# A change to a kernel

A Trainium2 kernel in raw Bass. Each change is traced through the code before it is run; then its result is given, and at the end why.

## The inputs

From the reference program:

~~~python
kernel_name = 'mk_gnn_preln_d1_gnn_r32_4bff94'
_drawn_inputs = setup_inputs
def setup_inputs(seed: int=0):
    np.random.seed(seed)
    _w = jnp.asarray
    def _rec_inputs():
        import jax
        import jax.numpy as jnp
        _gk = jax.random.key(seed)
        x = -1.686e-05 + 1 * jax.random.normal(jax.random.fold_in(_gk, 1), (3125, 160), jnp.float32)
        _s = jax.random.randint(jax.random.fold_in(_gk, 2), (25000,), 0, 3125, jnp.int32)
        _d = jax.random.randint(jax.random.fold_in(_gk, 3), (25000,), 0, 3125, jnp.int32)
        _loop = jnp.arange(3125, dtype=jnp.int32)
        src = jnp.concatenate([_s, _d, _loop])
        dst = jnp.concatenate([_d, _s, _loop])
        _o = jnp.argsort(dst, stable=True)
        src = src[_o]
        dst = dst[_o]
        edge_attr_4 = -0.000107899 + 1.00008 * jax.random.normal(jax.random.fold_in(_gk, 11), (53125, 4), jnp.float32)
        edge_attr_8 = jax.random.uniform(jax.random.fold_in(_gk, 12), (53125, 8), jnp.float32, 0.0, 1)
        return (x, src, dst, edge_attr_4, edge_attr_8)
    x, src, dst, edge_attr_4, edge_attr_8 = _rec_inputs()
    def _L0_gnn_setup():
        import jax, jax.numpy as jnp
        import numpy as np
        N = 50000
        E = 25000
        MUL0 = 64
        MUL1 = 32
        NB = 8
        HID = 64
        WNUM = MUL0 + MUL0 + MUL1 + MUL1
        D_IN = MUL0 + 3 * MUL1
        AVG_DEG = E / N
        key = jax.random.key(seed)
        ks = jax.random.split(key, 16)
        p = lambda i, s: jax.random.normal(ks[i], s, jnp.float32)
        return {'node_features': p(0, (N, D_IN)), 'edge_sh': p(1, (E, 4)), 'edge_embed': jax.random.uniform(ks[2], (E, NB), jnp.float32), 'W1_s': p(3, (MUL0, MUL0)), 'W1_v': p(4, (MUL1, MUL1)), 'fc_w1': p(5, (NB, HID)), 'fc_b1': jnp.zeros((HID,), jnp.float32), 'fc_w2': p(6, (HID, WNUM)) * 0.1, 'fc_b2': jnp.zeros((WNUM,), jnp.float32), 'W2_s': p(7, (96, 96)), 'W2_v': p(8, (96, MUL1)), 'Wsc_s': p(9, (MUL0, 96)), 'Wsc_v': p(10, (MUL1, MUL1)), 'edge_index': jax.random.randint(ks[11], (2, E), 0, N)}
    _L0_gnn_all = _L0_gnn_setup()
    _L0_gnn_in = {k: v for k, v in _L0_gnn_all.items() if k in ('W1_s', 'W1_v', 'fc_w1', 'fc_b1', 'fc_w2', 'fc_b2', 'W2_s', 'W2_v', 'Wsc_s', 'Wsc_v')}
    del _L0_gnn_all
    return {'x': x, 'src': src, 'dst': dst, 'edge_attr_4': edge_attr_4, 'edge_attr_8': edge_attr_8, 'L0_gnn_W1_s': _L0_gnn_in['W1_s'], 'L0_gnn_W1_v': _L0_gnn_in['W1_v'], 'L0_gnn_fc_w1': _L0_gnn_in['fc_w1'], 'L0_gnn_fc_b1': _L0_gnn_in['fc_b1'], 'L0_gnn_fc_w2': _L0_gnn_in['fc_w2'], 'L0_gnn_fc_b2': _L0_gnn_in['fc_b2'], 'L0_gnn_W2_s': _L0_gnn_in['W2_s'], 'L0_gnn_W2_v': _L0_gnn_in['W2_v'], 'L0_gnn_Wsc_s': _L0_gnn_in['Wsc_s'], 'L0_gnn_Wsc_v': _L0_gnn_in['Wsc_v']}
def setup_inputs(seed=0):
    import zlib
    import numpy as np
    out = dict(_drawn_inputs(seed))
    spreads = {'L0_gnn_fc_b1': (0.0, 0.1), 'L0_gnn_fc_b2': (0.0, 0.1)}
    factors = {}
    for name, (base, spread) in spreads.items():
        noise = np.random.default_rng([zlib.crc32(name.encode()), seed]).standard_normal(out[name].shape)
        drawn = base * np.exp(spread * noise) if base else spread * noise
        out[name] = jnp.asarray(drawn.astype(out[name].dtype))
    for name, factor in factors.items():
        out[name] = (out[name] * factor).astype(out[name].dtype)
    return out
~~~

## The kernel

This version passes the check below.

~~~python
from contextlib import ExitStack
import concourse.bass as bass
from concourse import mybir
F32 = mybir.dt.float32
I32 = mybir.dt.int32
ALU = mybir.AluOpType
ACT = mybir.ActivationFunctionType
AX = mybir.AxisListType
N = 3125
E = 53125
D = 160
S0, V0, NC = 64, 32, 3
VD = V0 * NC
NB, HID, WN = 8, 64, 192
TE = 128
QT = 4
NQ = -(-E // (TE * QT))
NT = NQ * QT
EP = NT * TE
SLOTS = 4
NI = NQ // SLOTS
WIN = 16
AC = 4
NTN = 125
NN = N // NTN
G = 5
NG = NN // G
PW = 96 + D + VD
LAG = 3
EPS = 1e-5
WARM = 11
assert NI * SLOTS == NQ and NN * NTN == N and NG * G == NN
def build(nc, x, src_t, dst_t, dst_q, sh_t, emb_t, w1s, w1v, fc1, fb1, fc2, fb2, w2s, w2v, wscs, wscv, out):
    ctx = ExitStack()
    with ctx:
        def sb(name, shape, dt=F32):
            return ctx.enter_context(nc.sbuf_tensor(name, shape, dt))
        def sem(name):
            return ctx.enter_context(nc.semaphore(name))
        x_sb = sb("x_sb", [NTN, NN, D])
        h_sb = sb("h_sb", [NTN, NN, D])
        prod_flat = sb("prod_flat", [NTN, NN * PW + 2 * (96 + D) - PW])
        prod = prod_flat[:, 0:NN * PW].rearrange("p (t w) -> p t w", w=PW)
        wo0 = sb("wo0", [128, 160])
        wo1 = sb("wo1", [128, WN])
        wo2 = sb("wo2", [128, V0])
        fc1_sb = sb("fc1_sb", [128, HID])
        emb = sb("emb", [128, SLOTS, QT * TE])
        fb1_sb = sb("fb1_sb", [HID, 1])
        fc2_sb = sb("fc2_sb", [128, WN])
        src_sb = sb("src_sb", [128, NT + (SLOTS - 1) * QT], I32)
        dstrel = sb("dstrel", [128, NT + QT])
        sh_sb = sb("sh_sb", [128, NT + QT, 4])
        iota = sb("iota", [128, WIN, 4])
        base = sb("base", [1, NT])
        base_i = sb("base_i", [1, NT], I32)
        widest_i = sb("widest_i", [1, 1], I32)
        agg = sb("agg", [128, (N + WIN) * AC])
        ps = ctx.enter_context(nc.psum_tensor("ps", [128, 8, 512], F32))
        table = nc.dram_tensor("table", [N, D], F32, kind="Internal").ap()
        dmin_d = nc.dram_tensor("dmin_d", [NQ, QT], F32, kind="Internal").ap()
        spread_d = nc.dram_tensor("spread_d", [NQ, QT], F32, kind="Internal").ap()
        agg_v = agg[:, 0:N * AC].rearrange("p (n c) -> p n c", c=AC)
        xv = x.rearrange("(t p) d -> p t d", p=NTN)
        tablev = table.rearrange("(t p) d -> p t d", p=NTN)
        outv = out.rearrange("(t p) d -> t p d", p=NTN)
        def vec(ap):
            return ap.rearrange("p (m c) -> p c m", c=NC)
        hid = sb("hid", [128, 2, QT * TE])
        tmp = ctx.enter_context(ExitStack())
        def sbt(name, shape, dt=F32):
            return tmp.enter_context(nc.sbuf_tensor(name, shape, dt))
        ident = sbt("ident", [128, 128])
        stats = sbt("stats", [NTN, NN, 6])
        meanvar = sbt("meanvar", [NTN, NN, 2])
        rstd = sbt("rstd", [NTN, NN])
        nmr = sbt("nmr", [NTN, NN])
        eps = sbt("eps", [NTN, 1])
        hT = sbt("hT", [VD, 4, 2, NTN])
        w_s = sbt("w_s", [VD, 96 + S0])
        w_v = sbt("w_v", [VD, 2, NC, V0])
        w_v_in = sbt("w_v_in", [VD, 2, V0])
        own_c = sbt("own_c", [VD, NC])
        dst_sb = sbt("dst_sb", [128, NT], I32)
        minb = sbt("minb", [128, NT])
        dq = sbt("dq", [NQ, QT, TE], I32)
        dmin = sbt("dmin", [NQ, QT])
        dmax = sbt("dmax", [NQ, QT])
        spread = sbt("spread", [NQ, QT])
        spreadrow = sbt("spreadrow", [1, NT])
        widest = sbt("widest", [1, 1])
        s_x = [sem(f"s_x{g}") for g in range(NG)]
        s_idx, s_dq, s_wn, s_wo, s_oz = (sem("s_" + n) for n in ("idx", "dq", "wn", "wo", "oz"))
        s_eps, s_ident, s_iota, s_agg = (sem("s_" + n) for n in ("eps", "ident", "iota", "agg"))
        s_stat, s_std, s_rstd, s_h, s_hT, s_hTsb = (sem("s_" + n) for n in ("stat", "std", "rstd", "h", "hT", "hTsb"))
        s_prod, s_sb, s_tabw, s_scaled, s_dve = (
            sem("s_" + n) for n in ("prod", "sb", "tabw", "scaled", "dve"))
        s_mm, s_mmout, s_mmb, s_spread = (sem("s_" + n) for n in ("mm", "mmout", "mmb", "spread"))
        node_loads = [
            (w_s[0:S0, 0:96], wscs), (w_s[0:S0, 96:160], w1s),
            (w_v_in[:, 0, :], w1v.unsqueeze(1).broadcast_to([V0, NC, V0])),
            (w_v_in[:, 1, :], wscv.unsqueeze(1).broadcast_to([V0, NC, V0])),
        ]
        other_loads = [
            (fc1_sb[0:NB, :], fc1), (fb1_sb[:, :], fb1), (fc2_sb[0:HID, :], fc2), (fc2_sb[HID:HID + 1, :], fb2),
            (wo0[0:64, 0:96], w2s[0:S0, :]), (wo0[64:96, 96:128], w2v[S0:96, :]), (wo0[96:128, 128:160], w2v[S0:96, :]),
            (wo1[0:32, 160:192], w2v[S0:96, :]), (wo1[32:64, 0:96], w2s[S0:96, :]), (wo1[64:128, 96:128], w2v[0:S0, :]),
            (wo2[64:128, :], w2v[0:S0, :]),
        ]
        def hT_ps(t):
            return ps[0:VD, t % 4, 0:2 * NTN].rearrange("p (a n) -> p a n", a=2)
        def prod_ps(t):
            return ps[0:NTN, 4 + t % 4, 0:PW]
        with nc.Block() as block:
            @block.sync
            def _(sp):
                for g in range(NG):
                    sp.dma_start(x_sb[:, g * G:g * G + G, :], xv[:, g * G:g * G + G, :]).then_inc(s_x[g], 16)
                    if g == 0:
                        sp.dma_start(dq[:, :, :], dst_q).then_inc(s_dq, 16)
                sp.dma_start(dst_sb[:, :], dst_t).then_inc(s_idx, 16)
                sp.wait_ge(s_mm, 1)
                sp.dma_start(dmin_d, dmin[:, :]).then_inc(s_mmout, 16)
                sp.dma_start(spread_d, spread[:, :]).then_inc(s_mmout, 16)
                sp.wait_ge(s_mmout, 32)
                flat = dmin_d.rearrange("q t -> (q t)").unsqueeze(0)
                sp.dma_start(minb[:, :], flat.broadcast_to([128, NT])).then_inc(s_mmb, 16)
                sp.dma_start(base[:, :], flat).then_inc(s_mmb, 16)
                sp.dma_start(spreadrow[:, :], spread_d.rearrange("q t -> (q t)").unsqueeze(0)).then_inc(s_mmb, 16)
                sp.dma_start(src_sb[:, 0:NT], src_t).then_inc(s_idx, 16)
                sp.dma_start(sh_sb[:, :, :], sh_t).then_inc(s_idx, 16)
                sp.wait_ge(s_oz, 1)
                for dst, w in other_loads:
                    sp.dma_start(dst, w).then_inc(s_wo, 16)
                for g in range(NG):
                    sp.wait_ge(s_sb, g * G + G)
                    sp.dma_start(tablev[:, g * G:g * G + G, :],
                                 prod[:, g * G:g * G + G, 96:96 + D]).then_inc(s_tabw, 16)
                sp.wait_ge(s_tabw, 16 * NG)
            @block.gpsimd
            def _(pool):
                nc.gpsimd.memset(ident[:, :], 0.0).then_inc(s_ident, 1)
                pool.wait_ge(s_ident, 1)
                nc.gpsimd.affine_select(out=ident[:, :], in_=ident[:, :], compare_op=ALU.not_equal, fill=1.0, base=0,
                                        pattern=[[-1, 128]], channel_multiplier=1).then_inc(s_ident, 1)
                nc.gpsimd.memset(fc1_sb[:, :], 0.0)
                nc.gpsimd.memset(fc2_sb[:, :], 0.0)
                nc.gpsimd.memset(wo0[:, :], 0.0)
                nc.gpsimd.memset(wo1[:, :], 0.0)
                nc.gpsimd.memset(wo2[:, :], 0.0).then_inc(s_oz, 1)
                nc.gpsimd.memset(src_sb[:, NT:], 0)
                nc.gpsimd.memset(dstrel[:, NT:], 0.0)
                nc.gpsimd.iota(iota[:, :, :], pattern=[[1, WIN], [0, 4]], base=0, channel_multiplier=0,
                               allow_small_or_imprecise_dtypes=True).then_inc(s_iota, 1)
                nc.gpsimd.memset(hid[:, :, :], 0.0).then_inc(s_agg, 1)
                nc.gpsimd.memset(emb[:, :, :], 0.0).then_inc(s_agg, 1)
                nc.gpsimd.memset(agg[:, :], 0.0).then_inc(s_agg, 1)
                pool.wait_ge(s_agg, 3)
                nc.gpsimd.memset(hid[HID:HID + 1, :, :], 1.0).then_inc(s_agg, 1)
                pool.wait_ge(s_iota, 1)
                pool.wait_ge(s_agg, 4)
            @block.scalar
            def _(act):
                def std(g):
                    act.wait_ge(s_stat, g + 1)
                    sl = slice(g * G, g * G + G)
                    nc.scalar.activation(rstd[:, sl], meanvar[:, sl, 1], ACT.Sqrt, bias=eps[:, 0:1]).then_inc(s_std, 1)
                def products(t):
                    act.wait_ge(s_prod, t + 1)
                    nc.scalar.copy(prod[:, t, :], prod_ps(t)).then_inc(s_sb, 1)
                for dst, w in node_loads:
                    act.dma_start(dst, w).then_inc(s_wn, 16)
                act.wait_ge(s_eps, 1)
                std(0)
                for g in range(NG):
                    if g + 1 < NG:
                        std(g + 1)
                    act.wait_ge(s_rstd, g + 1)
                    for t in range(g * G, g * G + G):
                        nc.scalar.activation(h_sb[:, t, :], x_sb[:, t, :], ACT.Relu, bias=nmr[:, t:t + 1],
                                             scale=rstd[:, t:t + 1]).then_inc(s_h, 1)
                        if t >= LAG:
                            products(t - LAG)
                for t in range(NN - LAG, NN):
                    products(t)
            @block.vector
            def _(dve):
                chain = [0]
                def link(ins):
                    chain[0] += 1
                    ins.then_inc(s_dve, 1)
                    dve.wait_ge(s_dve, chain[0])
                def statistics(g):
                    dve.wait_ge(s_x[g], 16)
                    for t in range(g * G, g * G + G):
                        ins = nc.vector.bn_stats(stats[:, t, :], x_sb[:, t, :])
                    link(ins)
                    for t in range(g * G, g * G + G):
                        ins = nc.vector.bn_aggr(meanvar[:, t, :], stats[:, t, :])
                    ins.then_inc(s_stat, 1)
                def h_columns(t):
                    dve.wait_ge(s_hT, t + 1)
                    if t >= 4:
                        dve.wait_ge(s_prod, t - 3)
                    nc.vector.tensor_copy(hT[:, t % 4, :, :], hT_ps(t)).then_inc(s_hTsb, 1)
                nc.vector.memset(eps[:, :], EPS).then_inc(s_eps, 1)
                nc.vector.memset(ps[64:96, 0:4, 0:2 * NTN], 0.0).then_inc(s_eps, 1)
                nc.vector.memset(w_s[S0:VD, :], 0.0)
                statistics(0)
                dve.wait_ge(s_dq, 16)
                nc.vector.tensor_reduce(dmin[:, :], dq[:, :, :], AX.X, ALU.min)
                link(nc.vector.tensor_reduce(dmax[:, :], dq[:, :, :], AX.X, ALU.max))
                nc.vector.tensor_tensor(spread[:, :], dmax[:, :], dmin[:, :], ALU.subtract).then_inc(s_mm, 1)
                a, b, c = S0 ** -0.5, V0 ** -0.5, (2.0 / 96.0) ** 0.5
                def output_weights():
                    dve.wait_ge(s_wo, 16 * len(other_loads))
                    for ap, k in ((wo0[:, :], c), (wo1[:, 96:192], c), (wo1[:, 0:96], c * 3.0 ** -0.5), (wo2[:, :], c)):
                        nc.vector.tensor_scalar_mul(ap, ap, k)
                def windows():
                    dve.wait_ge(s_idx, 48)
                    dve.wait_ge(s_mmb, 48)
                    link(nc.vector.scalar_tensor_tensor(dstrel[:, 0:NT], dst_sb[:, :], float(WIN), minb[:, :],
                                                        ALU.add, ALU.subtract))
                    nc.vector.tensor_scalar_add(base[:, :], base[:, :], -float(WIN))
                    link(nc.vector.tensor_reduce(widest[:, :], spreadrow[:, :], AX.X, ALU.max))
                    nc.vector.tensor_scalar_add(widest_i[:, :], widest[:, :], 1.0).then_inc(s_spread, 1)
                    dve.wait_ge(s_spread, 1)
                for g in range(NG):
                    sl = slice(g * G, g * G + G)
                    if g + 1 < NG:
                        statistics(g + 1)
                    dve.wait_ge(s_std, g + 1)
                    link(nc.vector.reciprocal(rstd[:, sl], rstd[:, sl]))
                    nc.vector.scalar_tensor_tensor(nmr[:, sl], meanvar[:, sl, 0], -1.0, rstd[:, sl],
                                                   ALU.mult, ALU.mult).then_inc(s_rstd, 1)
                    if g == 0:
                        dve.wait_ge(s_ident, 2)
                        link(nc.vector.tensor_reduce(own_c[:, :], ident[0:VD, 0:VD].rearrange("p (m c) -> p c m", c=NC),
                                                     AX.X, ALU.add))
                        link(nc.vector.tensor_scalar_mul(own_c[:, :], own_c[:, :], b))
                        dve.wait_ge(s_wn, 16 * len(node_loads))
                        nc.vector.tensor_scalar_mul(w_s[0:S0, :], w_s[0:S0, :], a)
                        for k in range(2):
                            ins = nc.vector.tensor_tensor(
                                w_v[:, k, :, :], w_v_in[:, k, :].unsqueeze(1).broadcast_to([VD, NC, V0]),
                                own_c[:, :].unsqueeze(2).broadcast_to([VD, NC, V0]), ALU.mult)
                        ins.then_inc(s_scaled, 1)
                    for t in range(g * G, g * G + G):
                        if t >= LAG:
                            h_columns(t - LAG)
                for t in range(NN - LAG, NN):
                    h_columns(t)
                windows()
                output_weights()
            @block.tensor
            def _(pe):
                pe.wait_ge(s_ident, 2)
                pe.wait_ge(s_eps, 2)
                for t in range(NN + 1):
                    if t < NN:
                        pe.wait_ge(s_h, t + 1)
                        if t >= 4:
                            pe.wait_ge(s_hTsb, t - 3)
                        nc.tensor.transpose(hT_ps(t)[0:S0, 0, :], h_sb[:, t, 0:S0], ident[0:NTN, 0:NTN])
                        nc.tensor.transpose(hT_ps(t)[:, 1, :], h_sb[:, t, S0:D],
                                            ident[0:NTN, 0:NTN]).then_inc(s_hT, 1)
                    if t >= 1:
                        u = t - 1
                        if u == 0:
                            pe.wait_ge(s_scaled, 1)
                        pe.wait_ge(s_hTsb, u + 1)
                        if u >= 4:
                            pe.wait_ge(s_sb, u - 3)
                        nc.tensor.matmul(prod_ps(u)[:, 0:160], hT[:, u % 4, 0, :], w_s[:, :],
                                         start=True, stop=True)
                        nc.tensor.matmul(prod_ps(u)[:, 160:352], hT[:, u % 4, 1, :], w_v.rearrange("p a c k -> p (a c k)"),
                                         start=True, stop=True).then_inc(s_prod, 1)
        tmp.close()
        idx = sb("idx", [128, SLOTS, QT], I32)
        gath = sb("gath", [128, SLOTS, QT, D])
        P = sb("P", [128, 2, QT, 2 * D])
        S = sb("S", [128, 2, QT, WIN, 4])
        total = sb("total", [NTN, 4, WN])
        gates = sb("gates", [NTN, 4, V0])
        res = sb("res", [NTN, 4, D])
        p_emb = [sem(f"p_emb{u}") for u in range(SLOTS)]
        p_gath = [sem(f"p_gath{u}") for u in range(SLOTS)]
        p_idx, p_hidps, p_hid, p_w, p_prod, p_S, p_out, p_agg, p_win = (
            sem("p_" + n) for n in ("idx", "hidps", "hid", "w", "prod", "S", "out", "agg", "win"))
        pass_sems = p_emb + p_gath + [p_idx, p_hidps, p_hid, p_w, p_prod, p_S, p_out, p_agg, p_win]
        def hid_ps(u):
            return ps[0:HID, u % 2, :]
        def w_ps(u):
            return ps[:, 2 + 2 * (u % 2):4 + 2 * (u % 2), :].rearrange("p b (j w) -> p (b j) w", j=2)
        def out_ps(u):
            return ps[:, 6 + u % 2, 0:QT * WIN * AC].rearrange("p (j n c) -> p j n c", j=QT, c=AC)
        end = nc.values_load(widest_i[0:1, 0:1], min_val=1, max_val=N,
                             skip_runtime_bounds_check_because="dst lies in [0, N)")
        def passes():
            with nc.Block() as block:
                @block.sync
                def _(sp):
                    def step(i, u):
                        q = i * SLOTS + u
                        if not (isinstance(i, int) and i == 0):
                            sp.wait_ge(p_hidps, q - SLOTS + 1)
                        sp.dma_start(emb[0:NB, u, :],
                                     emb_t[:, bass.ds(q * (QT * TE), QT * TE)]).then_inc(p_emb[u], 16)
                    for u in range(SLOTS):
                        step(0, u)
                    with sp.Fori(1, NI) as i:
                        for u in range(SLOTS):
                            step(i, u)
                @block.gpsimd
                def _(pool):
                    def step(i, u):
                        q = i * SLOTS + u
                        if not (isinstance(i, int) and i == 0):
                            pool.wait_ge(p_prod, q - SLOTS + 1)
                        pool.wait_ge(p_idx, q + 1)
                        nc.gpsimd.nop(nofuse=True)
                        for j in range(QT):
                            nc.gpsimd.indirect_dma_start(
                                gath[:, u, j, :], None, table,
                                bass.IndirectOffsetOnAxis(ap=idx[:, u, j:j + 1], axis=0)).then_inc(p_gath[u], 16)
                    for u in range(SLOTS):
                        step(0, u)
                    with pool.Fori(1, NI) as i:
                        for u in range(SLOTS):
                            step(i, u)
                @block.scalar
                def _(act):
                    def indices(q, u):
                        nc.scalar.copy(idx[:, u, :], src_sb[:, bass.ds(q * QT, QT)]).then_inc(p_idx, 1)
                    def step(i, u):
                        q = i * SLOTS + u
                        act.wait_ge(p_hidps, q + 1)
                        if not (isinstance(i, int) and q < 2):
                            act.wait_ge(p_w, q - 1)
                        nc.scalar.activation(hid[0:HID, u % 2, :], hid_ps(u), ACT.Silu, bias=fb1_sb[:, 0:1]).then_inc(p_hid, 1)
                        if not (isinstance(i, int) and q < 1):
                            act.wait_ge(p_prod, q)
                        indices(q + SLOTS - 1, (u + SLOTS - 1) % SLOTS)
                    for u in range(SLOTS - 1):
                        indices(u, u)
                    for u in range(SLOTS):
                        step(0, u)
                    with act.Fori(1, NI) as i:
                        for u in range(SLOTS):
                            step(i, u)
                @block.vector
                def _(dve):
                    nc.vector.memset(ps[:, 6:8, 0:QT * WIN * AC], 0.0)
                    nc.vector.tensor_scalar_add(dstrel[:, 0:NT], dstrel[:, 0:NT], -float(WIN))
                    nc.vector.tensor_scalar(base[:, :], base[:, :], float(WIN), float(N - 1),
                                            ALU.add, ALU.min).then_inc(p_win, 1)
                    dve.wait_ge(p_win, 1)
                    nc.vector.tensor_scalar_mul(base_i[:, :], base[:, :], float(AC)).then_inc(p_win, 1)
                    dve.wait_ge(p_win, 2)
                    def selector(q, u, j):
                        t = q * QT + j
                        return nc.vector.scalar_tensor_tensor(
                            S[:, u % 2, j, :, :], iota[:, :, :], dstrel[:, bass.ds(t, 1)],
                            sh_sb[:, bass.ds(t, 1), :].broadcast_to([128, WIN, 4]), ALU.is_equal, ALU.mult)
                    def products(i, q, u):
                        dve.wait_ge(p_gath[u], (i + 1) * (16 * QT))
                        dve.wait_ge(p_w, q + 1)
                        w, g = w_ps(u), gath[:, u, :, :]
                        xs = g[:, :, 0:S0].unsqueeze(2).broadcast_to([128, QT, 2, S0])
                        xvec = g[:, :, S0:D].rearrange("p j (c m) -> p j c m", c=NC)
                        pu = P[:, u % 2, :, :]
                        nc.vector.tensor_tensor(pu[:, :, 0:128].rearrange("p j (a m) -> p j a m", a=2),
                                                w[:, :, 0:128].rearrange("p j (a m) -> p j a m", a=2), xs, ALU.mult)
                        for a in range(2):
                            lo = 128 + VD * a
                            wv = w[:, :, 128 + V0 * a:128 + V0 * (a + 1)].unsqueeze(2).broadcast_to([128, QT, NC, V0])
                            ins = nc.vector.tensor_tensor(
                                pu[:, :, lo:lo + VD].rearrange("p j (c m) -> p j c m", c=NC), wv, xvec, ALU.mult)
                        ins.then_inc(p_prod, 1)
                    def add_windows(q, u, more=True):
                        _, cols = nc.values_load_multi_w_load_instructions(
                            base_i[0:1, bass.ds(q * QT, QT)], engines=[mybir.EngineType.DVE], min_val=0,
                            max_val=(N - 1) * AC, skip_runtime_bounds_check_because="base is clamped to [0, N)")
                        dve.wait_ge(p_out, q + 1)
                        for j in range(QT):
                            if more:
                                selector(q + 2, u, j).then_inc(p_S, 1)
                            if not (isinstance(q, int) and q == 0 and j == 0):
                                dve.wait_ge(p_agg, q * QT + j)
                            a = agg[:, bass.ds(cols[j], WIN * AC)]
                            nc.vector.tensor_tensor(a, ps[:, 6 + u % 2, j * WIN * AC:(j + 1) * WIN * AC], a,
                                                    ALU.add).then_inc(p_agg, 1)
                    def step(i, u):
                        q = i * SLOTS + u
                        if isinstance(i, int) and u < 2:
                            for j in range(QT):
                                selector(q, u, j).then_inc(p_S, 1)
                        else:
                            add_windows(q - 2, u)
                        products(i, q, u)
                    for u in range(SLOTS):
                        step(0, u)
                    with dve.Fori(1, NI) as i:
                        for u in range(SLOTS):
                            step(i, u)
                    add_windows(NQ - 2, 0, more=False)
                    add_windows(NQ - 1, 1, more=False)
                    dve.wait_ge(p_agg, NT)
                @block.tensor
                def _(pe):
                    def hidden(i, q, u):
                        pe.wait_ge(p_emb[u], (i + 1) * 16)
                        if not (isinstance(q, int) and q < 2):
                            pe.wait_ge(p_hid, q - 1)
                        nc.tensor.matmul(hid_ps(u), fc1_sb[:, :], emb[:, u, :], start=True,
                                         stop=True).then_inc(p_hidps, 1)
                    def weights(q, u):
                        pe.wait_ge(p_hid, q + 1)
                        if not (isinstance(q, int) and q < 2):
                            pe.wait_ge(p_prod, q - 1)
                        for j in range(QT):
                            ins = nc.tensor.matmul(w_ps(u)[:, j, 0:WN], hid[:, u % 2, j * TE:(j + 1) * TE],
                                                   fc2_sb[:, :], start=True, stop=True)
                        ins.then_inc(p_w, 1)
                    def put(oj, b, c, n, w, sj):
                        nc.tensor.matmul(oj[32 * b:32 * b + 32, :, c:c + n], w, sj[:, :, c:c + n],
                                         start=True, stop=True, tile_position=(0, 32 * b))
                    def scatter(q, u):
                        pe.wait_ge(p_prod, q + 1)
                        pe.wait_ge(p_S, q * QT + QT)
                        if not (isinstance(q, int) and q < 2):
                            pe.wait_ge(p_agg, q * QT - QT)
                        for j in range(QT):
                            pj, sj, oj = P[:, u % 2, j, :], S[:, u % 2, j, :, :], out_ps(u)[:, j, :, :]
                            vs, vv = pj[:, 128:128 + VD], pj[:, 128 + VD:128 + 2 * VD]
                            for b in range(2):
                                put(oj, b, 0, 1, pj[:, 32 * b:32 * b + 32], sj)
                            for b in range(2, 4):
                                put(oj, b, 1, 3, pj[:, 32 * b:32 * b + 32], sj)
                            for b in (2, 3):
                                put(oj, b, 0, 1, vs[:, 32 * (b - 2):32 * (b - 1)], sj)
                            nc.tensor.matmul(oj[0:32, :, 1], vs[:, 64:96], sj[:, :, 0], start=True, stop=True,
                                             tile_position=(0, 0))
                            for c in range(NC):
                                ins = nc.tensor.matmul(oj[32:64, :, 1], vv[:, V0 * c:V0 * (c + 1)], sj[:, :, 1 + c],
                                                       start=(c == 0), stop=(c == NC - 1), tile_position=(0, 32))
                        ins.then_inc(p_out, 1)
                    def step(i, u):
                        q = i * SLOTS + u
                        first = isinstance(i, int) and i == 0
                        hidden(i, q, u)
                        if not (first and u < 1):
                            weights(q - 1, u - 1)
                        if not (first and u < 2):
                            scatter(q - 2, u)
                    for _ in range(WARM):
                        nc.tensor.matmul(w_ps(0)[:, 0, 0:WN], fc2_sb[:, 0:128], fc2_sb[:, :], start=True, stop=True)
                    for u in range(SLOTS):
                        step(0, u)
                    with pe.Fori(1, NI) as i:
                        for u in range(SLOTS):
                            step(i, u)
                    weights(NQ - 1, SLOTS - 1)
                    scatter(NQ - 2, 0)
                    scatter(NQ - 1, 1)
                    for _ in range(WARM):
                        nc.tensor.matmul(w_ps(0)[:, 0, 0:WN], fc2_sb[:, 0:128], fc2_sb[:, :], start=True, stop=True)
            nums = [s.num for s in pass_sems]
            assert max(nums) - min(nums) + 1 == len(nums)
            nc.gpsimd.sem_clear(range(min(nums), max(nums) + 1))
            nc.all_engine_barrier()
        with nc.Fori(0, end, WIN):
            passes()
        e_ps, e_act, e_tot, e_res, e_xh, e_gate = (sem("e_" + n) for n in ("ps", "act", "tot", "res", "xh", "gate"))
        e_out = [sem(f"e_out{i}") for i in range(4)]
        def o_ps(t):
            return ps[0:NTN, t % 4, 0:WN]
        with nc.Block() as block:
            @block.tensor
            def _(pe):
                for t in range(NN):
                    if t >= 4:
                        pe.wait_ge(e_tot, t - 3)
                    a = agg_v[:, t * NTN:(t + 1) * NTN, :]
                    o = o_ps(t)
                    nc.tensor.matmul(o, a[:, :, 1], wo1[:, :], start=True, stop=False)
                    nc.tensor.matmul(o[:, 0:160], a[:, :, 0], wo0[:, :], start=False, stop=False)
                    nc.tensor.matmul(o[:, 128:160], a[:, :, 2], wo2[:, :], start=False, stop=False)
                    ins = nc.tensor.matmul(o[:, 160:192], a[:, :, 3], wo2[:, :], start=False, stop=True)
                    ins.then_inc(e_ps, 1)
            @block.scalar
            def _(act):
                for t in range(NN):
                    act.wait_ge(e_tot, t + 1)
                    if t >= 4:
                        act.wait_ge(e_out[t % 4], 16 * (t // 4))
                    nc.scalar.activation(gates[:, t % 4, :], total[:, t % 4, S0:96], ACT.Silu)
                    nc.scalar.activation(res[:, t % 4, 0:S0], total[:, t % 4, 0:S0], ACT.Silu).then_inc(e_act, 1)
            @block.gpsimd
            def _(pool):
                for t in range(NN):
                    nc.gpsimd.tensor_tensor(x_sb[:, t, :], x_sb[:, t, :], h_sb[:, t, :], ALU.add).then_inc(e_xh, 1)
            @block.vector
            def _(dve):
                def with_own(t):
                    dve.wait_ge(e_ps, t + 1)
                    nc.vector.tensor_tensor(
                        total[:, t % 4, :].rearrange("p (a w) -> p a w", a=2), o_ps(t).rearrange("p (a w) -> p a w", a=2),
                        own(t), ALU.add).then_inc(e_tot, 1)
                def own(t):
                    return prod_flat[:, t * PW:t * PW + 2 * (96 + D)].rearrange("p (a w) -> p a w", a=2)[:, :, 0:96]
                with_own(0)
                for t in range(NN):
                    if t + 1 < NN:
                        with_own(t + 1)
                    r = res[:, t % 4, :]
                    dve.wait_ge(e_act, t + 1)
                    g = gates[:, t % 4, :].unsqueeze(1).broadcast_to([NTN, NC, V0])
                    v = total[:, t % 4, 96:192].rearrange("p (c m) -> p c m", c=NC)
                    nc.vector.tensor_tensor(vec(r[:, S0:D]), v, g, ALU.mult).then_inc(e_gate, 1)
                    dve.wait_ge(e_xh, t + 1)
                    dve.wait_ge(e_gate, t + 1)
                    nc.vector.tensor_tensor(r, r, x_sb[:, t, :], ALU.add).then_inc(e_res, 1)
            @block.sync
            def _(sp):
                for t in range(NN):
                    sp.wait_ge(e_res, t + 1)
                    sp.dma_start(outv[t], res[:, t % 4, :]).then_inc(e_out[t % 4], 16)
                for i in range(4):
                    sp.wait_ge(e_out[i], 16 * len(range(i, NN, 4)))
def kernel(**inputs):
    import numpy as np
    import concourse.bacc as bacc
    from concourse.bass_utils import run_bass_kernel_spmd as run
    a = {k: np.asarray(v) for k, v in inputs.items()}
    pad = EP - E
    src = np.pad(a["src"], (0, pad), mode="edge")
    dst = np.pad(a["dst"], (0, pad), mode="edge")
    sh = np.pad(a["edge_attr_4"], ((0, pad + QT * TE), (0, 0)))
    emb = np.pad(a["edge_attr_8"], ((0, pad), (0, 0)))
    p = "L0_gnn_"
    arrays = {
        "x": a["x"],
        "src_t": src.reshape(NT, TE).T,
        "dst_t": dst.reshape(NT, TE).T,
        "dst_q": dst.reshape(NQ, QT, TE),
        "sh_t": sh.reshape(NT + QT, TE, 4).transpose(1, 0, 2),
        "emb_t": emb.T,
        "w1s": a[p + "W1_s"], "w1v": a[p + "W1_v"],
        "fc1": a[p + "fc_w1"], "fb1": a[p + "fc_b1"][:, None],
        "fc2": a[p + "fc_w2"], "fb2": a[p + "fc_b2"][None, :],
        "w2s": a[p + "W2_s"], "w2v": a[p + "W2_v"],
        "wscs": a[p + "Wsc_s"], "wscv": a[p + "Wsc_v"],
    }
    arrays = {k: np.ascontiguousarray(v) for k, v in arrays.items()}
    nc = bacc.Bacc("TRN2", target_bir_lowering=False, num_devices=1)
    aps = [nc.dram_tensor(k, v.shape, mybir.dt.from_np(v.dtype), kind="ExternalInput").ap() for k, v in arrays.items()]
    o = nc.dram_tensor("out", (N, D), F32, kind="ExternalOutput").ap()
    build(nc, *aps, o)
    r = run(nc, [arrays], core_ids=[0])
    return r.results[0]["out"]
~~~

## The check

Each version is built for the chip and then run in the instruction-level simulator with its race detector on. The run must end, and the outputs must be finite and agree with the reference within bounds. A version can fail by a data race, a semaphore race, a deadlock, NaN or inf, wrong values, a read of memory that it has not written, or a refusal by the build. The simulator fills memory that was never written with NaN and refuses most reads of bytes that still belong to an earlier tile.

## Change 1, to the kernel above

~~~diff
--- before.py
+++ after.py
@@ -20,7 +20,7 @@
 SLOTS = 4
 NI = NQ // SLOTS
 WIN = 16
-AC = 4
+AC = 3
 NTN = 125
 NN = N // NTN
 G = 5
@@ -28,7 +28,8 @@
 PW = 96 + D + VD
 LAG = 3
 EPS = 1e-5
-WARM = 11
+WARM = 14
+WARM_LAST, WARM_END = 8, 3
 assert NI * SLOTS == NQ and NN * NTN == N and NG * G == NN
 def build(nc, x, src_t, dst_t, dst_q, sh_t, emb_t, w1s, w1v, fc1, fb1, fc2, fb2, w2s, w2v, wscs, wscv, out):
     ctx = ExitStack()
@@ -43,7 +44,7 @@
         prod = prod_flat[:, 0:NN * PW].rearrange("p (t w) -> p t w", w=PW)
         wo0 = sb("wo0", [128, 160])
         wo1 = sb("wo1", [128, WN])
-        wo2 = sb("wo2", [128, V0])
+        wo2 = sb("wo2", [128, 2 * V0])
         fc1_sb = sb("fc1_sb", [128, HID])
         emb = sb("emb", [128, SLOTS, QT * TE])
         fb1_sb = sb("fb1_sb", [HID, 1])
@@ -93,6 +94,7 @@
         s_idx, s_dq, s_wn, s_wo, s_oz = (sem("s_" + n) for n in ("idx", "dq", "wn", "wo", "oz"))
         s_eps, s_ident, s_iota, s_agg = (sem("s_" + n) for n in ("eps", "ident", "iota", "agg"))
         s_stat, s_std, s_rstd, s_h, s_hT, s_hTsb = (sem("s_" + n) for n in ("stat", "std", "rstd", "h", "hT", "hTsb"))
+        s_tstat = sem("s_tstat")
         s_prod, s_sb, s_tabw, s_scaled, s_dve = (
             sem("s_" + n) for n in ("prod", "sb", "tabw", "scaled", "dve"))
         s_mm, s_mmout, s_mmb, s_spread = (sem("s_" + n) for n in ("mm", "mmout", "mmb", "spread"))
@@ -105,7 +107,7 @@
             (fc1_sb[0:NB, :], fc1), (fb1_sb[:, :], fb1), (fc2_sb[0:HID, :], fc2), (fc2_sb[HID:HID + 1, :], fb2),
             (wo0[0:64, 0:96], w2s[0:S0, :]), (wo0[64:96, 96:128], w2v[S0:96, :]), (wo0[96:128, 128:160], w2v[S0:96, :]),
             (wo1[0:32, 160:192], w2v[S0:96, :]), (wo1[32:64, 0:96], w2s[S0:96, :]), (wo1[64:128, 96:128], w2v[0:S0, :]),
-            (wo2[64:128, :], w2v[0:S0, :]),
+            (wo2[64:128, 0:V0], w2v[0:S0, :]), (wo2[0:64, V0:2 * V0], w2v[0:S0, :]),
         ]
         def hT_ps(t):
             return ps[0:VD, t % 4, 0:2 * NTN].rearrange("p (a n) -> p a n", a=2)
@@ -132,11 +134,11 @@
                 sp.wait_ge(s_oz, 1)
                 for dst, w in other_loads:
                     sp.dma_start(dst, w).then_inc(s_wo, 16)
-                for g in range(NG):
-                    sp.wait_ge(s_sb, g * G + G)
-                    sp.dma_start(tablev[:, g * G:g * G + G, :],
-                                 prod[:, g * G:g * G + G, 96:96 + D]).then_inc(s_tabw, 16)
-                sp.wait_ge(s_tabw, 16 * NG)
+                stores = [(g * G, g * G + G) for g in range(NG - 1)] + [(NN - G, NN - 2), (NN - 2, NN)]
+                for t0, t1 in stores:
+                    sp.wait_ge(s_sb, t1)
+                    sp.dma_start(tablev[:, t0:t1, :], prod[:, t0:t1, 96:96 + D]).then_inc(s_tabw, 16)
+                sp.wait_ge(s_tabw, 16 * len(stores))
             @block.gpsimd
             def _(pool):
                 nc.gpsimd.memset(ident[:, :], 0.0).then_inc(s_ident, 1)
@@ -173,12 +175,12 @@
                 act.wait_ge(s_eps, 1)
                 std(0)
                 for g in range(NG):
-                    if g + 1 < NG:
-                        std(g + 1)
                     act.wait_ge(s_rstd, g + 1)
                     for t in range(g * G, g * G + G):
                         nc.scalar.activation(h_sb[:, t, :], x_sb[:, t, :], ACT.Relu, bias=nmr[:, t:t + 1],
                                              scale=rstd[:, t:t + 1]).then_inc(s_h, 1)
+                        if t % G == 1 and g + 1 < NG:
+                            std(g + 1)
                         if t >= LAG:
                             products(t - LAG)
                 for t in range(NN - LAG, NN):
@@ -190,14 +192,21 @@
                     chain[0] += 1
                     ins.then_inc(s_dve, 1)
                     dve.wait_ge(s_dve, chain[0])
-                def statistics(g):
-                    dve.wait_ge(s_x[g], 16)
-                    for t in range(g * G, g * G + G):
-                        ins = nc.vector.bn_stats(stats[:, t, :], x_sb[:, t, :])
-                    link(ins)
+                def tile_stats(t):
+                    if t % G == 0:
+                        dve.wait_ge(s_x[t // G], 16)
+                    nc.vector.bn_stats(stats[:, t, :], x_sb[:, t, :]).then_inc(s_tstat, 1)
+                def mean_and_variance(g):
+                    dve.wait_ge(s_tstat, g * G + G)
                     for t in range(g * G, g * G + G):
                         ins = nc.vector.bn_aggr(meanvar[:, t, :], stats[:, t, :])
                     ins.then_inc(s_stat, 1)
+                def scale_and_bias(g):
+                    sl = slice(g * G, g * G + G)
+                    dve.wait_ge(s_std, g + 1)
+                    link(nc.vector.reciprocal(rstd[:, sl], rstd[:, sl]))
+                    nc.vector.scalar_tensor_tensor(nmr[:, sl], meanvar[:, sl, 0], -1.0, rstd[:, sl],
+                                                   ALU.mult, ALU.mult).then_inc(s_rstd, 1)
                 def h_columns(t):
                     dve.wait_ge(s_hT, t + 1)
                     if t >= 4:
@@ -206,7 +215,9 @@
                 nc.vector.memset(eps[:, :], EPS).then_inc(s_eps, 1)
                 nc.vector.memset(ps[64:96, 0:4, 0:2 * NTN], 0.0).then_inc(s_eps, 1)
                 nc.vector.memset(w_s[S0:VD, :], 0.0)
-                statistics(0)
+                for t in range(G):
+                    tile_stats(t)
+                mean_and_variance(0)
                 dve.wait_ge(s_dq, 16)
                 nc.vector.tensor_reduce(dmin[:, :], dq[:, :, :], AX.X, ALU.min)
                 link(nc.vector.tensor_reduce(dmax[:, :], dq[:, :, :], AX.X, ALU.max))
@@ -225,29 +236,32 @@
                     link(nc.vector.tensor_reduce(widest[:, :], spreadrow[:, :], AX.X, ALU.max))
                     nc.vector.tensor_scalar_add(widest_i[:, :], widest[:, :], 1.0).then_inc(s_spread, 1)
                     dve.wait_ge(s_spread, 1)
+                for t in range(G, 2 * G):
+                    tile_stats(t)
+                mean_and_variance(1)
+                scale_and_bias(0)
+                dve.wait_ge(s_ident, 2)
+                link(nc.vector.tensor_reduce(own_c[:, :], ident[0:VD, 0:VD].rearrange("p (m c) -> p c m", c=NC),
+                                             AX.X, ALU.add))
+                link(nc.vector.tensor_scalar_mul(own_c[:, :], own_c[:, :], b))
+                dve.wait_ge(s_wn, 16 * len(node_loads))
+                nc.vector.tensor_scalar_mul(w_s[0:S0, :], w_s[0:S0, :], a)
+                for k in range(2):
+                    ins = nc.vector.tensor_tensor(
+                        w_v[:, k, :, :], w_v_in[:, k, :].unsqueeze(1).broadcast_to([VD, NC, V0]),
+                        own_c[:, :].unsqueeze(2).broadcast_to([VD, NC, V0]), ALU.mult)
+                ins.then_inc(s_scaled, 1)
                 for g in range(NG):
-                    sl = slice(g * G, g * G + G)
-                    if g + 1 < NG:
-                        statistics(g + 1)
-                    dve.wait_ge(s_std, g + 1)
-                    link(nc.vector.reciprocal(rstd[:, sl], rstd[:, sl]))
-                    nc.vector.scalar_tensor_tensor(nmr[:, sl], meanvar[:, sl, 0], -1.0, rstd[:, sl],
-                                                   ALU.mult, ALU.mult).then_inc(s_rstd, 1)
-                    if g == 0:
-                        dve.wait_ge(s_ident, 2)
-                        link(nc.vector.tensor_reduce(own_c[:, :], ident[0:VD, 0:VD].rearrange("p (m c) -> p c m", c=NC),
-                                                     AX.X, ALU.add))
-                        link(nc.vector.tensor_scalar_mul(own_c[:, :], own_c[:, :], b))
-                        dve.wait_ge(s_wn, 16 * len(node_loads))
-                        nc.vector.tensor_scalar_mul(w_s[0:S0, :], w_s[0:S0, :], a)
-                        for k in range(2):
-                            ins = nc.vector.tensor_tensor(
-                                w_v[:, k, :, :], w_v_in[:, k, :].unsqueeze(1).broadcast_to([VD, NC, V0]),
-                                own_c[:, :].unsqueeze(2).broadcast_to([VD, NC, V0]), ALU.mult)
-                        ins.then_inc(s_scaled, 1)
-                    for t in range(g * G, g * G + G):
+                    for k in range(G):
+                        t = g * G + k
+                        if g + 2 < NG:
+                            tile_stats(t + 2 * G)
                         if t >= LAG:
                             h_columns(t - LAG)
+                        if k == 2 and g + 1 < NG:
+                            scale_and_bias(g + 1)
+                    if g + 2 < NG:
+                        mean_and_variance(g + 2)
                 for t in range(NN - LAG, NN):
                     h_columns(t)
                 windows()
@@ -323,6 +337,8 @@
                             nc.gpsimd.indirect_dma_start(
                                 gath[:, u, j, :], None, table,
                                 bass.IndirectOffsetOnAxis(ap=idx[:, u, j:j + 1], axis=0)).then_inc(p_gath[u], 16)
+                    nc.gpsimd.tensor_copy(idx[:, 0:SLOTS - 1, :], src_sb[:, 0:(SLOTS - 1) * QT].rearrange(
+                        "p (q j) -> p q j", j=QT)).then_inc(p_idx, SLOTS - 1)
                     for u in range(SLOTS):
                         step(0, u)
                     with pool.Fori(1, NI) as i:
@@ -341,8 +357,6 @@
                         if not (isinstance(i, int) and q < 1):
                             act.wait_ge(p_prod, q)
                         indices(q + SLOTS - 1, (u + SLOTS - 1) % SLOTS)
-                    for u in range(SLOTS - 1):
-                        indices(u, u)
                     for u in range(SLOTS):
                         step(0, u)
                     with act.Fori(1, NI) as i:
@@ -350,7 +364,6 @@
                             step(i, u)
                 @block.vector
                 def _(dve):
-                    nc.vector.memset(ps[:, 6:8, 0:QT * WIN * AC], 0.0)
                     nc.vector.tensor_scalar_add(dstrel[:, 0:NT], dstrel[:, 0:NT], -float(WIN))
                     nc.vector.tensor_scalar(base[:, :], base[:, :], float(WIN), float(N - 1),
                                             ALU.add, ALU.min).then_inc(p_win, 1)
@@ -422,8 +435,8 @@
                             ins = nc.tensor.matmul(w_ps(u)[:, j, 0:WN], hid[:, u % 2, j * TE:(j + 1) * TE],
                                                    fc2_sb[:, :], start=True, stop=True)
                         ins.then_inc(p_w, 1)
-                    def put(oj, b, c, n, w, sj):
-                        nc.tensor.matmul(oj[32 * b:32 * b + 32, :, c:c + n], w, sj[:, :, c:c + n],
+                    def put(oj, b, col, n, comp, w, sj):
+                        nc.tensor.matmul(oj[32 * b:32 * b + 32, :, col:col + n], w, sj[:, :, comp:comp + n],
                                          start=True, stop=True, tile_position=(0, 32 * b))
                     def scatter(q, u):
                         pe.wait_ge(p_prod, q + 1)
@@ -434,13 +447,13 @@
                             pj, sj, oj = P[:, u % 2, j, :], S[:, u % 2, j, :, :], out_ps(u)[:, j, :, :]
                             vs, vv = pj[:, 128:128 + VD], pj[:, 128 + VD:128 + 2 * VD]
                             for b in range(2):
-                                put(oj, b, 0, 1, pj[:, 32 * b:32 * b + 32], sj)
-                            for b in range(2, 4):
-                                put(oj, b, 1, 3, pj[:, 32 * b:32 * b + 32], sj)
-                            for b in (2, 3):
-                                put(oj, b, 0, 1, vs[:, 32 * (b - 2):32 * (b - 1)], sj)
-                            nc.tensor.matmul(oj[0:32, :, 1], vs[:, 64:96], sj[:, :, 0], start=True, stop=True,
-                                             tile_position=(0, 0))
+                                x0 = pj[:, 32 * b:32 * b + 32]
+                                x1 = pj[:, 64 + 32 * b:96 + 32 * b]
+                                put(oj, b, 0, 1, 0, x0, sj)
+                                put(oj, 2 + b, 1, 2, 1, x1, sj)
+                                put(oj, b, 2, 1, 3, x1, sj)
+                                put(oj, 2 + b, 0, 1, 0, vs[:, 32 * b:32 * b + 32], sj)
+                            put(oj, 0, 1, 1, 0, vs[:, 64:96], sj)
                             for c in range(NC):
                                 ins = nc.tensor.matmul(oj[32:64, :, 1], vv[:, V0 * c:V0 * (c + 1)], sj[:, :, 1 + c],
                                                        start=(c == 0), stop=(c == NC - 1), tile_position=(0, 32))
@@ -453,18 +466,21 @@
                             weights(q - 1, u - 1)
                         if not (first and u < 2):
                             scatter(q - 2, u)
-                    for _ in range(WARM):
-                        nc.tensor.matmul(w_ps(0)[:, 0, 0:WN], fc2_sb[:, 0:128], fc2_sb[:, :], start=True, stop=True)
+                    def warm(n):
+                        for _ in range(n):
+                            nc.tensor.matmul(w_ps(1)[:, 0, 0:WN], fc2_sb[:, 0:128], fc2_sb[:, :], start=True, stop=True)
                     for u in range(SLOTS):
+                        if u == 2:
+                            warm(WARM)
                         step(0, u)
                     with pe.Fori(1, NI) as i:
                         for u in range(SLOTS):
                             step(i, u)
                     weights(NQ - 1, SLOTS - 1)
                     scatter(NQ - 2, 0)
+                    warm(WARM_LAST)
                     scatter(NQ - 1, 1)
-                    for _ in range(WARM):
-                        nc.tensor.matmul(w_ps(0)[:, 0, 0:WN], fc2_sb[:, 0:128], fc2_sb[:, :], start=True, stop=True)
+                    warm(WARM_END)
             nums = [s.num for s in pass_sems]
             assert max(nums) - min(nums) + 1 == len(nums)
             nc.gpsimd.sem_clear(range(min(nums), max(nums) + 1))
@@ -485,8 +501,7 @@
                     o = o_ps(t)
                     nc.tensor.matmul(o, a[:, :, 1], wo1[:, :], start=True, stop=False)
                     nc.tensor.matmul(o[:, 0:160], a[:, :, 0], wo0[:, :], start=False, stop=False)
-                    nc.tensor.matmul(o[:, 128:160], a[:, :, 2], wo2[:, :], start=False, stop=False)
-                    ins = nc.tensor.matmul(o[:, 160:192], a[:, :, 3], wo2[:, :], start=False, stop=True)
+                    ins = nc.tensor.matmul(o[:, 128:192], a[:, :, 2], wo2[:, :], start=False, stop=True)
                     ins.then_inc(e_ps, 1)
             @block.scalar
             def _(act):
~~~

### Trace

1. The diff, hunk by hunk.
- `AC = 3`: changes `agg`, `agg_v`, `out_ps`, `base_i` and the window width.
- `WARM = 14`, with new `WARM_LAST` = 8 and `WARM_END` = 3.
- `wo2` becomes [128, 64], with a twelfth entry in `other_loads`.
- New semaphore `s_tstat`.
- The last table store is split in two.
- ACT's `std(g + 1)` moves to after the second tile of a group.
- DVE statistics are split into `tile_stats`, `mean_and_variance` and `scale_and_bias`, and reordered.
- The first three index slots are now copied on Pool with `then_inc(p_idx, SLOTS - 1)`; ACT's three copies are gone.
- The memset of PSUM banks 6 and 7 is removed.
- `put` and `scatter` are remapped to three columns.
- The warm matmuls write `w_ps(1)`, placed before step(0,2), between the last two scatters, and at the end.
- The final accumulation has three matmuls instead of four.

2. Does `AC = 3` stay in bounds? `base` is clamped to 3124, so the largest column is 9372. Adding 48 gives 9420, and `agg` holds 3141*3 = 9423. `out_ps` uses 4*16*3 = 192 columns of a 512-column bank. `iota` and `S` keep 4 components, which is what `sj[:, :, comp:comp + n]` indexes, up to comp 3. In bounds.

3. With the memset gone, is every PSUM element that `add_windows` reads written?
- Quadrant 0: col 0 (x0), col 2 (comp 3), col 1 (`vs[:, 64:96]`).
- Quadrant 1: col 0, col 2, and col 1 by the `vv` chain.
- Quadrants 2 and 3: cols 1 and 2 by the n=2 put, col 0 by `vs`.

All 12 pairs are covered. The Trainium skill's PSUM page says a starting matmul clears bits over the bank and the quadrants written. The three `vv` matmuls in quadrant 1 are consecutive, so nothing clears their bits midway. Complete.

4. Do the weights match? Column 2 holds comp 2 on partitions 64–127, and `wo2[64:128, 0:32]` sends it to output 128:160. It holds comp 3 on partitions 0–63, and `wo2[0:64, 32:64]` sends it to 160:192. The remaining quadrants of `wo2` are zeroed before `s_oz`, and the `tensor_scalar_mul` covers all of it. The wait `16 * len(other_loads)` grows to 192. The opening matmul on `wo1` wrote all 192 columns, so the later ones add. The values agree.

5. Table stores: groups 0–3, then (20,23) and (23,25), waiting on `s_sb` 23 and 25; the final wait is 16*6 = 96. Consistent.

6. Can the preamble deadlock?
- DVE finishes stats 0 and 1, so `s_stat` is 2. `scale_and_bias(0)` needs `s_std` 1, and ACT's std(0) supplies it.
- ACT runs h(0), h(1), then std(1), which needs `s_stat` 2, already given.
- DVE at g=0, k=2 waits for `s_std` 2: supplied without any product.
- Middle group, g=2: before std(3), ACT has done products(7), which needs h_columns(7), issued by DVE at t=10. DVE waits for `s_std` 4 only at t=12. std(3) needs `s_stat` 4, given at the end of DVE's group 1.
- Last group: no std and no scale.

`mean_and_variance` waits `s_tstat` (g+1)*5, counted by one in-order engine. `meanvar` reaches `scale_and_bias` through `s_stat` and `s_std`. No cycle, no lost ordering.

7. Index slots. Pool issues `nc.gpsimd.tensor_copy(idx[:, 0:SLOTS - 1, :], ...)).then_inc(p_idx, SLOTS - 1)`, then in step(0,0) `pool.wait_ge(p_idx, q + 1)`, that is 1. Can anything else reach 1? ACT's step(0,0) waits `p_hidps` 1, does the Silu, skips the `p_prod` wait because q < 1, and runs `indices(3, 3)` with `.then_inc(p_idx, 1)`. `p_hidps` 1 comes from PE's hidden(0), which waits only for `p_emb[0]`, a sync DMA. Nothing on that path depends on Pool.

So `p_idx` may be 1 from ACT's write of slot 3 while Pool's copy of slots 0–2 is still running. Pool's wait for 1 then passes, and the indirect DMA reads idx[:, 0, :]. The skill's GPSIMD page warns that consecutive Pool instructions are no barrier between cores; completion gates only what waits on the semaphore. Before the change ACT alone incremented `p_idx`, so each count named one slot. Now the wait for 1 can be met by either engine's increment. In practice the small copy probably lands before a DMA plus a matmul and a Silu, but no edge says so.

8. Do the later counts share this? ACT's second increment waits `p_prod` 1, hence gather 0 and Pool's wait for 1, but not necessarily Pool's +3 under the alternative order. Only the first ACT increment is free of Pool in the intended schedule. That is enough: two unordered sources feed one wait, and either alone can meet it.

9. First warm: at u=2 PE has issued hidden(0), hidden(1) and weights(0) into banks 2–3. The warm writes bank 4. DVE reads banks 4–5 only after `p_w` 2, which comes from weights(1) later in the same PE queue. Matmuls complete in order, so this is safe. In later windows `nc.all_engine_barrier()` separates it from earlier reads.

10. `warm(WARM_LAST)`: NQ = 104. `weights(103, 3)` writes `w_ps(1)`, banks 4–5, and raises `p_w` to 104. `scatter(102, 0)` waits `p_prod` 103, `p_S` 412 and `p_agg` 404. None of these needs products(103): add_windows(100) and products(102) satisfy them. Then eight matmuls overwrite `w_ps(1)[:, 0, 0:192]` in bank 4. DVE's products(103) reads `w[:, :, 0:128]` from the same bank after `p_w` 104, with no edge between them. The PE wait for `p_prod` 104 comes only in scatter(103), after the warm. This is an unordered PSUM write against a read, and a possible bank collision, in every window.

11. `warm(WARM_END)` follows scatter(103), whose `p_prod` 104 wait closes its reads. Safe.

12. Weighing: two ordering faults exist. The ambiguous `p_idx` wait occurs at the opening of the first window, on Pool's first gather. The bank 4 overwrite occurs at the end of that window, 104 steps later. Both are missing edges on every schedule. The semaphore one should be met first, so the forecast is a semaphore race, with the bank 4 data race as the main alternative.

Verdict before the run: it fails with a semaphore race (chance of passing: 3 in 100).

### Result

The version failed with a semaphore race.

~~~text
SemaphoreRace: Activation (I-832) increments semaphore 138:p_idx from 3 to 4 and is not ordered after Pool (I-690)'s wait for it >= 1, which can be met by Pool (I-688) (incremented it to 3) and also by this update: on hardware the wait may pass after either.
~~~

## Trying a fix

Step 7 found it: I-832 is ACT's `indices(3, 3)`, I-688 Pool's copy raising 138:p_idx to 3, I-690 Pool's wait for 1. ACT must wait for 3 before incrementing. Step 10's bank 4 overwrite is mended too, by warming the already-read `w_ps(0)`.

~~~diff
--- before.py
+++ after.py
@@ -357,4 +357,6 @@
                         if not (isinstance(i, int) and q < 1):
                             act.wait_ge(p_prod, q)
+                        else:
+                            act.wait_ge(p_idx, SLOTS - 1)
                         indices(q + SLOTS - 1, (u + SLOTS - 1) % SLOTS)
                     for u in range(SLOTS):
@@ -467,7 +469,7 @@
                         if not (first and u < 2):
                             scatter(q - 2, u)
-                    def warm(n):
+                    def warm(n, half=1):
                         for _ in range(n):
-                            nc.tensor.matmul(w_ps(1)[:, 0, 0:WN], fc2_sb[:, 0:128], fc2_sb[:, :], start=True, stop=True)
+                            nc.tensor.matmul(w_ps(half)[:, 0, 0:WN], fc2_sb[:, 0:128], fc2_sb[:, :], start=True, stop=True)
                     for u in range(SLOTS):
                         if u == 2:
@@ -479,5 +481,5 @@
                     weights(NQ - 1, SLOTS - 1)
                     scatter(NQ - 2, 0)
-                    warm(WARM_LAST)
+                    warm(WARM_LAST, 0)
                     scatter(NQ - 1, 1)
                     warm(WARM_END)
~~~

ACT's first increment now follows Pool's increment to 3, so the early waits can only be met by the copy; later ACT increments stay in ACT's order. Pool's copy waits for nothing, so no cycle arises. The last-but-one warm writes bank 2, whose reader `products(102)` is closed by the wait for `p_prod` 103. The remaining risk is a fault elsewhere in the reordered preamble or the removed memset, where the trace's counts hold. Chance of passing: 88 in 100.

The patched version passed the check.

The run confirms that the two repairs together pass; neither was run alone, so the bank 4 hunk is not proven by itself, and the patched version was not run on a chip. The added wait cures the fault. It gives up the freedom of ACT's `indices(3, 3)` to run before Pool's copy in each window. Another place to mend is the copy itself, which could fill slot 3 too and add 4, with ACT's `indices(3, 3)` left out; that was not run.

## Why change 1 failed

The rule is the race detector's: an increment that a wait did not count but that can help to meet it must be ordered after the wait, or after the increments that it counted. ACT's increment was ordered after neither. In the original kernel ACT alone incremented `p_idx`, in queue order, so count q + 1 meant that the indices of step q were written.

The repair gives the second order: ACT's first increment now follows Pool's.

On a chip too, by the message, the wait may pass after either increment. For ACT's increment to come first needs a slow copy; not run.

For step 10's possible bank collision the rule is the skill's PSUM page: two engines must not be in one bank and quadrant at once.

The trace in hindsight. Step 7 decided it, and it holds: it named Pool's wait and ACT's `indices(3, 3)` as the second source.

Recounted: NQ = 104, `agg` 9423 columns against 9420, `p_S` 412, `p_agg` 404, `s_tabw` 96, 12 quadrant-column pairs.

Step 7's remark that the copy "probably lands before" is a guess; the run's order, 3 and then 4, agrees with it.

Step 10's bank 4 overwrite by `warm(WARM_LAST)` is not named by the message, so no run shows it; it rests on the code alone. The patched version does not have it: those eight matmuls write bank 2, whose last reader, `products(102)`, is closed by the `p_prod` 103 wait in `scatter(102, 0)`.

To carry over. When part of a producer's work moves to another engine but keeps incrementing the same semaphore, check for each wait, from the lowest count up, whether an increment that it is not meant to count can help to meet it. Such an increment is safe when it is ordered after the wait, or after the increments that the wait is meant to count.
